# A change to a kernel

A Trainium2 kernel in Tile for eight cores. Each change is traced through the code before it is run; then its result is given, and at the end why.

## The inputs

From the reference program:

~~~python
kernel_name = 'mk_recurrent_d1_jaxref_r4_57ef6a'
~~~

The reference program's inputs, by name, type and shape, before any split over the cores:

~~~text
L0_attn_x: bfloat16 [4, 1024, 256]
L0_attn_Wq: bfloat16 [256, 1024]
L0_attn_bq: bfloat16 [1024]
L0_attn_Wkv: bfloat16 [256, 256]
L0_attn_bkv: bfloat16 [256]
L0_attn_Wo: bfloat16 [1024, 256]
L0_ffn_router_w: bfloat16 [256, 8]
L0_ffn_router_b: bfloat16 [8]
L0_ffn_w1: bfloat16 [8, 256, 1024]
L0_ffn_b1: bfloat16 [8, 1024]
L0_ffn_w2: bfloat16 [8, 1024, 256]
L0_ffn_b2: bfloat16 [8, 256]
~~~

## The kernel

This version passes the check below.

~~~python
import math
import ml_dtypes
import numpy as np
import concourse.bass as bass
import concourse.tile as tile
from concourse import libnrt, mybir
dt = mybir.dt
AF = mybir.ActivationFunctionType
ALU = mybir.AluOpType
AX = mybir.AxisListType
BF, F16, F32, I32, U32 = dt.bfloat16, dt.float16, dt.float32, dt.int32, dt.uint32
T, D, H, HD, E, FF = 1024, 256, 8, 128, 8, 1024
NB = T // 128
CAP = 512
SCALE = 1.0 / math.sqrt(HD)
NEG = -1.0e30
def input_shard_spec():
    return {"L0_attn_x": (("core_a", "core_b"), None, None)}
def _tables():
    pos = np.arange(T, dtype=np.float32)[:, None]
    inv = np.exp(-math.log(10000.0) * np.arange(0, HD, 2, dtype=np.float32) / HD).astype(np.float32)
    ang = pos * inv[None, :]
    pe = np.zeros((T, HD), np.float32)
    pe[:, 0::2] = np.sin(ang)
    pe[:, 1::2] = np.cos(ang)
    blk = pe.reshape(NB, 64, 2, HD).transpose(0, 2, 1, 3)
    pe_k = np.ascontiguousarray(blk.reshape(T, HD).T).astype(np.float16)
    pe_q = np.stack([np.ascontiguousarray(blk[:, h].reshape(512, HD).T) for h in range(2)]).astype(np.float16)
    r = np.arange(64)
    ktok = (2 * r[None, :] + np.arange(2)[:, None]).reshape(128)
    mask = np.zeros((2, 128, 192), np.float32)
    for h in range(2):
        m = np.where(ktok[None, :] > (2 * r + h)[:, None], NEG, 0.0)
        mask[h, :, 0:128] = np.concatenate([m, m])
        mask[h, :, 128:192] = m.T
    return pe_k, pe_q, mask.astype(ml_dtypes.bfloat16)
def kernel(tc, ins, outs):
    nc = tc.nc
    out = outs[0]
    x = ins["L0_attn_x"]
    pid = nc.partition_id()
    half = pid % 2
    pe_k_np, pe_q_np, mask_np = _tables()
    pe_k_d = nc.inline_tensor(pe_k_np, name="pe_k_table")
    pe_q_d = nc.inline_tensor(pe_q_np, name="pe_q_table")
    mask_d = nc.inline_tensor(mask_np, name="mask_table")
    with (
        tc.sbuf_pool(name="const", bufs=1) as cp,
        tc.sbuf_pool(name="work", bufs=2) as wp,
        tc.tile_pool(name="dr", bufs=1, space=bass.MemoryType.DRAM) as dp,
        tc.psum_pool(name="ps_v", bufs=3) as ps_v,
        tc.psum_pool(name="ps_t", bufs=1) as ps_t,
    ):
        V = nc.vector
        ps_s_cm = tc.psum_pool(name="ps_s", bufs=2)
        ps_s = ps_s_cm.__enter__()
        xk = cp.tile([128, NB, D], BF, name="xk", tag="ba")
        xv = x[0].rearrange("(g j r s) d -> g s r j d", g=2, r=64, s=2)
        for g in (1, 0):
            for s in range(2):
                eng = nc.sync if s == 0 else nc.scalar
                eng.dma_start(out=xk[64 * s:64 * s + 64, 4 * g:4 * g + 4, :], in_=xv[g, s])
        vec = cp.tile([128, 128], BF, name="vec")
        V.memset(vec[:], 0.0)
        wact = cp.tile([128, 1], F32, name="wact")
        V.memset(wact[:], 0.0)
        nc.scalar.activation(wact[:], wact[:], AF.Exp)
        wkv = cp.tile([128, 2, 256], BF, name="wkv")
        nc.sync.dma_start(out=wkv[:], in_=ins["L0_attn_Wkv"][:, :].rearrange("(k p) n -> p k n", p=128))
        wq = cp.tile([128, 2, 1024], BF, name="wq", tag="bb")
        nc.sync.dma_start(out=wq[:], in_=ins["L0_attn_Wq"][:, :].rearrange("(k p) n -> p k n", p=128))
        nc.scalar.dma_start(out=vec[0:8, :], in_=ins["L0_attn_bq"][:].rearrange("(a b) -> a b", b=128))
        nc.scalar.dma_start(out=vec[8:10, :], in_=ins["L0_attn_bkv"][:].rearrange("(a b) -> a b", b=128))
        nc.scalar.dma_start(out=vec[10:74, :], in_=ins["L0_ffn_b1"][:, :].rearrange("e (a b) -> (e a) b", b=128))
        nc.scalar.dma_start(out=vec[74:90, :], in_=ins["L0_ffn_b2"][:, :].rearrange("e (a b) -> (e a) b", b=128))
        peq = cp.tile([128, 512], F16, name="peq")
        nc.sync.dma_start(out=peq[:], in_=pe_q_d[bass.ds(half, 1)].rearrange("s p n -> (s p) n"))
        pek = cp.tile([128, T], F16, name="pek")
        nc.sync.dma_start(out=pek[:], in_=pe_k_d[:, :])
        xo = cp.tile([128, 4, D], BF, name="xo")
        nc.sync.dma_start(out=xo[:], in_=x[0].rearrange("(t p s) d -> s p t d", p=128, s=2)[bass.ds(half, 1)].rearrange("s p t d -> (s p) t d"))
        maskb = cp.tile([128, 192], BF, name="maskb")
        nc.sync.dma_start(out=maskb[:], in_=mask_d[bass.ds(half, 1)].rearrange("s p n -> (s p) n"))
        rw = cp.tile([128, 2, E], BF, name="rw")
        nc.sync.dma_start(out=rw[:], in_=ins["L0_ffn_router_w"][:, :].rearrange("(k p) e -> p k e", p=128))
        bvb = cp.tile([128, HD], BF, name="bvb")
        nc.sync.dma_start(out=bvb[:], in_=ins["L0_attn_bkv"][HD:2 * HD].partition_broadcast(128))
        rb = cp.tile([128, E], BF, name="rb")
        nc.sync.dma_start(out=rb[:], in_=ins["L0_ffn_router_b"][:].partition_broadcast(128))
        wo = cp.tile([128, H, D], BF, name="wo")
        w1 = cp.tile([128, E, 2, FF], BF, name="w1")
        w2 = cp.tile([128, E, 8, D], BF, name="w2")
        nc.sync.dma_start(out=wo[:], in_=ins["L0_attn_Wo"][:, :].rearrange("(h p) n -> p h n", p=128))
        for e in range(E):
            nc.sync.dma_start(out=w1[:, e], in_=ins["L0_ffn_w1"][e].rearrange("(k p) n -> p k n", p=128))
            nc.sync.dma_start(out=w2[:, e], in_=ins["L0_ffn_w2"][e].rearrange("(c p) n -> p c n", p=128))
        warm = cp.tile([128, 512], BF, name="warm")
        V.memset(warm[:], 0.0)
        wps0 = ps_t.tile([128, 512], F32, name="wps0", tag="pt")
        for i in range(26):
            nc.tensor.matmul(wps0[:], lhsT=warm[:, 0:128], rhs=warm[:], start=True, stop=True)
        mhalf = cp.tile([128, 12], F32, name="mhalf")
        nc.gpsimd.memset(mhalf[:], -0.5)
        id16 = cp.tile([128, 128], F16, name="id16")
        nc.gpsimd.memset(id16[:], 1.0)
        nc.gpsimd.affine_select(out=id16[:], in_=id16[:], pattern=[[-1, 128]], compare_op=ALU.is_equal, fill=0.0, base=0, channel_multiplier=1)
        idb = cp.tile([128, 128], BF, name="idb")
        V.tensor_copy(out=idb[:], in_=id16[:])
        mv = cp.tile([128, 12, 2], F32, name="mv")
        rstd = cp.tile([128, 12], F32, name="rstd")
        xn = cp.tile([128, NB, D], F16, name="xn", tag="bc")
        xno = cp.tile([128, 4, D], BF, name="xno")
        def ln_stats(src, base):
            for j in range(4):
                st = wp.tile([128, 6], F32, name="st", bufs=4)
                V.bn_stats(out=st[:], in_=src[:, j, :])
                V.bn_aggr(out=mv[:, base + j, :], in_=st[:])
            ve = wp.tile([128, 4], F32, name="ve")
            V.tensor_scalar(out=ve[:], in0=mv[:, base:base + 4, 1], scalar1=1e-5, scalar2=None, op0=ALU.add)
            nc.gpsimd.tensor_tensor(out=rstd[:, base:base + 4], in0=ve[:], in1=mhalf[:, base:base + 4], op=ALU.pow)
        def ln_apply(src, dst, base):
            for j in range(4):
                V.tensor_scalar(out=dst[:, j, :], in0=src[:, j, :], scalar1=mv[:, base + j, 0:1], scalar2=rstd[:, base + j:base + j + 1], op0=ALU.subtract, op1=ALU.mult)
        for g in (1, 0):
            ln_stats(xk[:, 4 * g:4 * g + 4, :], 4 * g)
        xnT = cp.tile([128, 2, T], F16, name="xnT", tag="bd")
        kT = cp.tile([128, T], F16, name="kT")
        v = cp.tile([128, NB, HD + 1], BF, name="v")
        nc.gpsimd.memset(v[:, :, HD:HD + 1], 1.0)
        vps = ps_v.tile([128, 128], BF, name="vps", tag="pv")
        nc.tensor.transpose(vps[:], vec[:], idb[:])
        vt = cp.tile([128, 128], F32, name="vt")
        ones = cp.tile([128, 128], BF, name="ones")
        nc.gpsimd.memset(ones[:], 1.0)
        maskT = cp.tile([128, H, 64], BF, name="maskT")
        nc.gpsimd.tensor_copy(out=maskT[:], in_=maskb[:, 128:192].unsqueeze(1).to_broadcast([128, H, 64]))
        q16 = cp.tile([128, NB, H, 64], F16, name="q16")
        h64 = half * 64
        def kproj(g):
            kp = ps_v.tile([128, 512], F32, name="kp", tag="pv")
            for k in range(2):
                nc.tensor.matmul(kp[:], lhsT=wkv[:, k, 0:128], rhs=xnT[:, k, 512 * g:512 * g + 512], start=(k == 0), stop=(k == 1))
            V.scalar_tensor_tensor(out=kT[:, 512 * g:512 * g + 512], in0=kp[:], scalar=vt[:, 8:9], in1=pek[:, 512 * g:512 * g + 512], op0=ALU.add, op1=ALU.add)
        def qproj(g, mode):
            for h2 in range(4):
                if mode == "pe":
                    qp = ps_s.tile([128, 2, 512], F32, name="qp", tag="sp")
                else:
                    qp = ps_v.tile([128, 2, 256], F32, name="qp", tag="pv")
                for a in range(2):
                    hd = 2 * h2 + a
                    act = mode == "pe" and a == 1
                    qv = qp[:, a, 0:256].rearrange("p (m c) -> p m c", c=64)
                    for k in range(2):
                        nc.tensor.matmul(qv, lhsT=wq[:, k, 128 * hd:128 * hd + 128], rhs=xnT[:, k, 512 * g:512 * g + 512].rearrange("p (m c) -> p m c", c=128)[:, :, bass.ds(h64, 64)], start=(k == 0), stop=(k == 1 and not act))
                    if act:
                        nc.tensor.matmul(qp[:, a, 0:256], lhsT=id16[:], rhs=peq[:, 256 * g:256 * g + 256], start=False, stop=True)
                        nc.scalar.activation(q16[:, 4 * g:4 * g + 4, hd, :], qv, AF.Identity, bias=vt[:, hd:hd + 1])
                    else:
                        V.scalar_tensor_tensor(out=q16[:, 4 * g:4 * g + 4, hd, :], in0=qv, scalar=vt[:, hd:hd + 1], in1=peq[:, 256 * g:256 * g + 256].rearrange("p (m c) -> p m c", c=64), op0=ALU.add, op1=ALU.add)
        def vproj(g):
            vp = ps_v.tile([128, 4, 128], F32, name="vp", tag="pv")
            for j in range(4):
                for k in range(2):
                    nc.tensor.matmul(vp[:, j, :], lhsT=xnT[:, k, 512 * g + 128 * j:512 * g + 128 * j + 128], rhs=wkv[:, k, 128:256], start=(k == 0), stop=(k == 1))
            V.tensor_tensor(out=v[:, 4 * g:4 * g + 4, 0:HD], in0=vp[:], in1=bvb[:].unsqueeze(1).to_broadcast([128, 4, HD]), op=ALU.add)
        for g in (1, 0):
            ln_apply(xk[:, 4 * g:4 * g + 4, :], xn[:, 4 * g:4 * g + 4, :], 4 * g)
            tp = ps_v.tile([128, 2, 512], F16, name="tp", tag="pv")
            for j in range(4):
                for k in range(2):
                    nc.tensor.transpose(tp[:, k, 128 * j:128 * j + 128], xn[:, 4 * g + j, 128 * k:128 * k + 128], id16[:])
            if g == 1:
                V.tensor_copy(out=vt[:], in_=vps[:])
            for k in range(2):
                eng = V.tensor_copy if k == 0 else nc.scalar.copy
                eng(xnT[:, k, 512 * g:512 * g + 512], tp[:, k, :])
            if g == 1:
                qproj(1, "pe")
        kproj(0)
        kproj(1)
        aT = cp.tile([128, 4, H, 128], BF, name="aT")
        s_sb = cp.tile([128, 4, D], BF, name="s_sb")
        rcall = cp.tile([128, 7, 4], F32, name="rcall")
        negc = cp.tile([128, 1], F32, name="negc")
        steps = []
        for m in range(NB - 1, 0, -1):
            js = list(range(m + 1))
            for i in range(0, m + 1, 2):
                steps.append((m, js[i:i + 2]))
        sidx = {m: [i for i, st_ in enumerate(steps) if st_[0] == m] for m in range(1, NB)}
        pts, pvs = {}, {}
        def scores(i):
            m, js = steps[i]
            sp = ps_s.tile([128, 2, 512], F32, name="sp")
            qv = q16[:, m, :, :].rearrange("p a c -> p (a c)")
            for a, j in enumerate(js):
                nc.tensor.matmul(sp[:, a, :], lhsT=kT[:, 128 * j:128 * j + 128], rhs=qv, start=True, stop=(j != m))
                if j == m:
                    nc.tensor.matmul(sp[:, a, :], lhsT=idb[:], rhs=maskT[:].rearrange("p a c -> p (a c)"), start=False, stop=True)
            if i == 0:
                cm = cp.tile([128, 1], BF, name="cm")
                V.tensor_reduce(out=cm[:], in_=sp[:, 0, :], op=ALU.max, axis=AX.X)
                cps = ps_t.tile([128, 1], F32, name="cps", tag="pt")
                nc.tensor.matmul(cps[:], lhsT=ones[:], rhs=cm[:], start=True, stop=True)
                V.tensor_scalar(out=negc[:], in0=cps[:], scalar1=-1.06 * SCALE / 128.0, scalar2=None, op0=ALU.mult)
            if js[0] == 0:
                pts[m] = wp.tile([128, NB, 512], BF, name="pt", tag="hh")
            n = len(js)
            nc.scalar.activation(pts[m][:, js[0]:js[0] + n, :], sp[:, 0:n, :], AF.Exp, bias=negc[:, 0:1], scale=SCALE)
        def values(m, u):
            p = u // 2
            if u % 2 == 0:
                pvs[m, p] = ps_v.tile([128, 2, HD + 1], F32, name=f"pv{p}", tag="pv")
            pv = pvs[m, p]
            for j in range(m + 1):
                nc.tensor.matmul(pv[:, u % 2, :], lhsT=pts[m][:, j, 128 * u:128 * u + 128], rhs=v[:, j, :], start=(j == 0), stop=(j == m))
            if u % 2 == 1:
                rc = rcall[:, m - 1, 2 * p:2 * p + 2]
                V.reciprocal(out=rc, in_=pv[:, :, HD])
                an = wp.tile([128, 2, HD], BF, name=f"an{p}", bufs=2)
                V.tensor_tensor(out=an[:], in0=pv[:, :, 0:HD], in1=rc.unsqueeze(2).to_broadcast([128, 2, HD]), op=ALU.mult)
                ans.setdefault(m, []).append(an)
        ans = {}
        def flush(m):
            tp = ps_t.tile([128, 4, 128], BF, name="atp", tag="pt")
            for u in range(4):
                nc.tensor.transpose(tp[:, u, :], ans[m][u // 2][:, u % 2, :], idb[:])
            t, q = m // 2, m % 2
            V.tensor_copy(out=aT[:, t, :, 64 * q:64 * q + 64], in_=tp[:].rearrange("p u (h c) -> p (u h) c", h=2))
        def exact_unit(m, hp, pT):
            n = 128 * (m + 1)
            sp = ps_s.tile([128, T], F32, name="spx", tag="sp")
            lhsT = q16[:, m, 2 * hp:2 * hp + 2, :].rearrange("p a c -> p (a c)")
            for c0 in range(0, n, 512):
                w = min(512, n - c0)
                nc.tensor.matmul(sp[:, c0:c0 + w], lhsT=lhsT, rhs=kT[:, c0:c0 + w], start=True, stop=(c0 + w != n))
            nc.tensor.matmul(sp[:, n - 128:n], lhsT=idb[:], rhs=maskb[:, 0:128], start=False, stop=True)
            nm = wp.tile([128, 1], F32, name="nm", bufs=4)
            V.tensor_reduce(out=nm[:], in_=sp[:, 0:n], op=ALU.max, axis=AX.X, negate=True)
            V.tensor_scalar(out=nm[:], in0=nm[:], scalar1=SCALE, scalar2=None, op0=ALU.mult)
            w = 1024 if m else 128
            pr = wp.tile([128, w], F16, name=f"pr{w}", tag="a1" if m else "pr", bufs=1 if m else 4)
            sm = wp.tile([128, 1], F32, name="sm", bufs=4)
            nc.scalar.activation(pr[:, 0:n], sp[:, 0:n], AF.Exp, bias=nm[:, 0:1], scale=SCALE, accum_out=sm[:])
            rc = wp.tile([128, 1], F32, name="rc", bufs=4)
            V.reciprocal(out=rc[:], in_=sm[:])
            V.tensor_scalar(out=pr[:, 0:n], in0=pr[:, 0:n], scalar1=rc[:, 0:1], scalar2=None, op0=ALU.mult)
            return pr
        def exact_t(m, hp, pr, pT):
            tp = ps_t.tile([128, NB, 128], F16, name="ptp", tag="pt")
            for j in range(m + 1):
                nc.tensor.transpose(tp[:, j, :], pr[:, 128 * j:128 * j + 128], id16[:])
            V.tensor_copy(out=pT[:, 0:m + 1, 128 * hp:128 * hp + 128], in_=tp[:, 0:m + 1, :])
        def exact_v(m, pT):
            ap_ = ps_v.tile([128, H, 64], F32, name="ap_", tag="pv")
            for j in range(m + 1):
                nc.tensor.matmul(ap_[:].rearrange("p h c -> p (h c)"), lhsT=v[:, j, 0:HD], rhs=pT[:, j, :], start=(j == 0), stop=(j == m))
            t, q = m // 2, m % 2
            V.tensor_copy(out=aT[:, t, :, 64 * q:64 * q + 64], in_=ap_[:])
        def attn_exact(m):
            pT = cp.tile([128, NB, 512], F16, name="pT", tag="ct")
            for hp in range(4):
                exact_t(m, hp, exact_unit(m, hp, pT), pT)
            exact_v(m, pT)
        S4 = [128, 4, E]
        R = {}
        def router_a():
            R["tri"] = tri = cp.tile([128, 128], BF, name="tri")
            nc.gpsimd.affine_select(out=tri[:], in_=ones[:], pattern=[[1, 128]], compare_op=ALU.is_gt, fill=0.0, base=0, channel_multiplier=-1)
            R["io8"] = io8 = cp.tile([128, E], F32, name="io8")
            nc.gpsimd.iota(io8[:], pattern=[[1, E]], base=0, channel_multiplier=0, allow_small_or_imprecise_dtypes=True)
            R["iot"] = iot = cp.tile([128, T], F16, name="iot")
            nc.gpsimd.iota(iot[:], pattern=[[1, T]], base=0, channel_multiplier=0, allow_small_or_imprecise_dtypes=True)
            ln_stats(xo[:], 8)
            op_ = ps_v.tile([128, 2, 512], BF, name="op_", tag="pv")
            for t in range(4):
                for k in range(2):
                    nc.tensor.transpose(op_[:, k, 128 * t:128 * t + 128], xo[:, t, 128 * k:128 * k + 128], idb[:])
            xoT = cp.tile([128, 2, 512], BF, name="xoT", tag="fin")
            V.tensor_copy(out=xoT[:], in_=op_[:])
            rp = ps_v.tile([128, 5, E], F32, name="rp", tag="pv")
            for k in range(2):
                nc.tensor.matmul(rp[:, 4, :], lhsT=ones[:], rhs=rw[:, k, :], start=(k == 0), stop=(k == 1))
            for t in range(4):
                for k in range(2):
                    nc.tensor.matmul(rp[:, t, :], lhsT=xoT[:, k, 128 * t:128 * t + 128], rhs=rw[:, k, :], start=(k == 0), stop=(k == 1))
            rs_ = cp.tile([128, 5, E], F32, name="rs_")
            V.tensor_copy(out=rs_[:], in_=rp[:])
            lg = cp.tile(S4, F32, name="lg")
            tmp = cp.tile(S4, F32, name="tmp")
            V.tensor_tensor(out=tmp[:], in0=rs_[:, 4:5, :].to_broadcast(S4), in1=mv[:, 8:12, 0:1].to_broadcast(S4), op=ALU.mult)
            V.tensor_tensor(out=lg[:], in0=rs_[:, 0:4, :], in1=tmp[:], op=ALU.subtract)
            V.tensor_tensor(out=lg[:], in0=lg[:], in1=rstd[:, 8:12].unsqueeze(2).to_broadcast(S4), op=ALU.mult)
            V.tensor_tensor(out=lg[:], in0=lg[:], in1=rb[:].unsqueeze(1).to_broadcast(S4), op=ALU.add)
            R["mx"] = mx = cp.tile([128, 4, 8], F32, name="mx")
            ix = cp.tile([128, 4, 8], U32, name="ix")
            for t in range(4):
                V.max(out=mx[:, t, :], in_=lg[:, t, :])
                V.max_index(out=ix[:, t, :], in_max=mx[:, t, :], in_values=lg[:, t, :])
            ixf = cp.tile([128, 4, 2], F32, name="ixf")
            V.tensor_copy(out=ixf[:], in_=ix[:, :, 0:2])
            R["oh"] = oh = [cp.tile(S4, F32, name=f"oh{i}") for i in range(2)]
            for i in range(2):
                V.tensor_tensor(out=oh[i][:], in0=io8[:].unsqueeze(1).to_broadcast(S4), in1=ixf[:, :, i:i + 1].to_broadcast(S4), op=ALU.is_equal)
            R["keep"] = keep = cp.tile(S4, BF, name="keep")
            V.tensor_tensor(out=keep[:], in0=oh[0][:], in1=oh[1][:], op=ALU.add)
            ln_apply(xo[:], xno[:], 8)
        def router_b():
            keep, oh, tri = R["keep"], R["oh"], R["tri"]
            cpz = ps_v.tile([128, 5, E], F32, name="cpz", tag="pv")
            for t in range(4):
                for u in range(t):
                    nc.tensor.matmul(cpz[:, t, :], lhsT=ones[:], rhs=keep[:, u, :], start=(u == 0), stop=False)
                nc.tensor.matmul(cpz[:, t, :], lhsT=tri[:], rhs=keep[:, t, :], start=(t == 0), stop=True)
            for t in range(4):
                nc.tensor.matmul(cpz[:, 4, :], lhsT=ones[:], rhs=keep[:, t, :], start=(t == 0), stop=(t == 3))
            sc = [cp.tile([128, 16], F32, name=f"sc{i}") for i in range(4)]
            for i in range(4):
                nc.gpsimd.memset(sc[i][:], 0.0)
            V.tensor_copy(out=sc[0][:, 8:16], in_=cpz[:, 4, :])
            for i in range(3):
                V.tensor_tensor(out=sc[i + 1][:, 8:16], in0=sc[i][:, 8:16], in1=sc[i][:, 8 - (1 << i):16 - (1 << i)], op=ALU.add)
            R["ni"] = ni = cp.tile([128, 16], I32, name="ni")
            base = sc[3][:, 7:15]
            pos = cp.tile(S4, F32, name="pos")
            V.tensor_tensor(out=pos[:], in0=cpz[:, 0:4, :], in1=base.unsqueeze(1).to_broadcast(S4), op=ALU.add)
            R["pf"], R["si"] = [], []
            for i in range(2):
                V.tensor_tensor(out=oh[i][:], in0=oh[i][:], in1=pos[:], op=ALU.mult)
                pf = cp.tile([128, 4], F32, name=f"pf{i}")
                V.tensor_reduce(out=pf[:], in_=oh[i][:], op=ALU.add, axis=AX.X)
                si = cp.tile([128, 4], U32, name=f"si{i}")
                V.tensor_copy(out=si[:], in_=pf[:])
                R["pf"].append(pf)
                R["si"].append(si)
            sent = []
            for t in range(4):
                for i in range(2):
                    d = nc.gpsimd.indirect_dma_start(out=xdr[:, :], out_offset=bass.IndirectOffsetOnAxis(ap=R["si"][i][:, t:t + 1], axis=0), in_=xno[:, t, :], in_offset=None)
                    for p in sent:
                        tc.declare_no_dep(d.ins, p.ins, reason="the slots of all scatters are distinct rows")
                    sent.append(d)
            for i in range(2):
                nc.gpsimd.memset(yTe[i][:], 0.0)
            nc.gpsimd.memset(xsT[:, :, T:], 0.0)
            V.tensor_scalar(out=ni[:, 0:8], in0=sc[0][:, 8:16], scalar1=1.0, scalar2=None, op0=ALU.max)
            V.tensor_copy(out=ni[:, 8:16], in_=base)
            R["xg"] = xg = cp.tile([128, 8, D], BF, name="xg", tag="ba")
            rd = nc.sync.dma_start(out=xg[:], in_=xdr[:, :].rearrange("(c p) d -> p c d", p=128))
            for p in sent:
                tc.add_manual_dep(rd.ins, p.ins.name, mybir.DependencyInfo(mybir.DependencyClass.Sync, mybir.DependencyReason.DATA), reason="reads the rows of every scatter")
            mx = R["mx"]
            gd = cp.tile([128, 4], F32, name="gd")
            V.tensor_tensor(out=gd[:], in0=mx[:, :, 1], in1=mx[:, :, 0], op=ALU.subtract)
            ge = cp.tile([128, 4], F32, name="ge")
            nc.scalar.activation(ge[:], gd[:], AF.Exp)
            R["g"] = g = [cp.tile([128, 4], F32, name=f"g{i}") for i in range(2)]
            V.tensor_scalar(out=g[0][:], in0=ge[:], scalar1=1.0, scalar2=None, op0=ALU.add)
            V.reciprocal(out=g[0][:], in_=g[0][:])
            V.tensor_tensor(out=g[1][:], in0=g[0][:], in1=ge[:], op=ALU.mult)
        ct = cp.tile([128, 4, T], F16, name="ct", tag="ct")
        cs = cp.tile([128, 8, 4, 128], F16, name="cs")
        def gate_rows(t):
            a1 = wp.tile([128, T], F16, name="a1", bufs=1)
            V.tensor_scalar(out=ct[:, t, :], in0=R["iot"][:], scalar1=R["pf"][0][:, t:t + 1], scalar2=R["g"][0][:, t:t + 1], op0=ALU.is_equal, op1=ALU.mult)
            V.tensor_scalar(out=a1[:], in0=R["iot"][:], scalar1=R["pf"][1][:, t:t + 1], scalar2=R["g"][1][:, t:t + 1], op0=ALU.is_equal, op1=ALU.mult)
            V.tensor_tensor(out=ct[:, t, :], in0=ct[:, t, :], in1=a1[:], op=ALU.add)
        def gate_cols(i):
            tp = ps_v.tile([128, 2, 4, 128], F16, name="ctp", tag="pv")
            for a in range(2):
                for t in range(4):
                    nc.tensor.transpose(tp[:, a, t, :], ct[:, t, 256 * i + 128 * a:256 * i + 128 * a + 128], id16[:])
            V.tensor_copy(out=cs[:, 2 * i:2 * i + 2], in_=tp[:])
        xsT = cp.tile([128, 2, T + CAP], BF, name="xsT")
        yT = cp.tile([128, 2, T + CAP], BF, name="yT")
        def dispatch(i):
            tp = ps_v.tile([128, 2, 512], BF, name="xtp", tag="pv")
            for k in range(2):
                for c in range(4):
                    nc.tensor.transpose(tp[:, k, 128 * c:128 * c + 128], R["xg"][:, 4 * i + c, 128 * k:128 * k + 128], idb[:])
            for k in range(2):
                eng = V.tensor_copy if k == 0 else nc.scalar.copy
                eng(xsT[:, k, 512 * i:512 * i + 512], tp[:, k, :])
        engs = {"pe": nc.tensor, "act": nc.scalar, "dve": nc.vector}
        ET = {"pe": mybir.EngineType.PE, "act": mybir.EngineType.Activation, "dve": mybir.EngineType.DVE}
        regs, bases = {}, {}
        def load_counts():
            why = "counts are clamped to at least 1 and at most 512 tokens route to one expert"
            _, cv = nc.values_load_multi_w_load_instructions(R["ni"][0:1, 0:8], engines=list(ET.values()), min_val=1, max_val=CAP, skip_runtime_bounds_check_because=why)
            _, bv = nc.values_load_multi_w_load_instructions(R["ni"][0:1, 8:16], engines=list(ET.values()) + [mybir.EngineType.Pool], min_val=0, max_val=T, skip_runtime_bounds_check_because="prefix sums of the counts, which add up to 1024")
            for nm, eng in engs.items():
                for e0 in (0, 4):
                    rr_ = [eng.shape_register(e0 + i) for i in range(4)]
                    eng.move_shape(rr_, [[(1, cv[e0 + i])] for i in range(4)])
                    for i in range(4):
                        regs[nm, e0 + i] = rr_[i]
            for e in range(E):
                bases[e] = bv[e]
        def dyn(ap, nm, e):
            return ap.shape_from_register(regs[nm, e])
        hhs, xss, P = {}, {}, {}
        yTe = [cp.tile([128, 2, CAP], BF, name=f"yTe{i}") for i in range(2)]
        def up(e, c2):
            if c2 == 0:
                hhs[e] = wp.tile([128, 8, CAP], BF, name="hh", tag="hh")
                xss[e] = wp.tile([128, 2, CAP], BF, name="xs", bufs=3)
                eng = nc.gpsimd if e > 1 else V
                eng.tensor_copy(out=xss[e][:], in_=xsT[:, :, bass.ds(bases[e], CAP)])
            hh = hhs[e]
            for a in range(2):
                c = 2 * c2 + a
                hp = P["h"].tile([128, CAP], F32, name="hp", tag="hp")
                for k in range(2):
                    nc.tensor.matmul(dyn(hp[:], "pe", e), lhsT=w1[:, e, k, 128 * c:128 * c + 128], rhs=dyn(xss[e][:, k, :], "pe", e), start=(k == 0), stop=(k == 1))
                b = vt[:, 10 + 8 * e + c:11 + 8 * e + c]
                if a == 0:
                    nc.scalar.activation(dyn(hh[:, c, :], "act", e), dyn(hp[:], "act", e), AF.Relu, bias=b)
                else:
                    V.tensor_scalar(out=dyn(hh[:, c, :], "dve", e), in0=dyn(hp[:], "dve", e), scalar1=b, scalar2=0.0, op0=ALU.add, op1=ALU.max)
        yps = {}
        def down(e, k, hf):
            if hf == 0:
                yps[e, k] = ps_v.tile([128, CAP], F32, name="yp", tag="pv")
            yp = yps[e, k]
            for c in range(4 * hf, 4 * hf + 4):
                nc.tensor.matmul(dyn(yp[:], "pe", e), lhsT=w2[:, e, c, 128 * k:128 * k + 128], rhs=dyn(hhs[e][:, c, :], "pe", e), start=(c == 0), stop=(c == 7))
            if hf == 1:
                b = vt[:, 74 + 2 * e + k:75 + 2 * e + k]
                if k == 0:
                    nc.scalar.activation(dyn(yTe[e % 2][:, k, :], "act", e), dyn(yp[:], "act", e), AF.Identity, bias=b)
                else:
                    V.tensor_scalar(out=dyn(yTe[e % 2][:, k, :], "dve", e), in0=dyn(yp[:], "dve", e), scalar1=b, scalar2=None, op0=ALU.add)
                    V.tensor_copy(out=yT[:, :, bass.ds(bases[e], CAP)], in_=yTe[e % 2][:])
        xdr = dp.tile([T, D], BF, name="xdr")
        for i in sidx[7]:
            scores(i)
            if i == 1:
                vproj(0)
                router_a()
            if i == 2:
                qproj(0, "dve")
                vproj(1)
        prs = {}
        pT0 = cp.tile([128, 1, 512], F16, name="pT0")
        for m in range(NB - 1, 0, -1):
            nxt = list(sidx[m - 1]) if m > 1 else []
            for u in range(4):
                if nxt and (u == 0 or len(nxt) >= 4 - u):
                    scores(nxt.pop(0))
                values(m, u)
                if u == 1 and m + 1 in ans:
                    flush(m + 1)
                if m == 7 and u == 0:
                    router_b()
                if m == 6:
                    gate_rows(u)
                if m == 5:
                    prs[u] = exact_unit(0, u, None)
                if m == 4:
                    exact_t(0, u, prs[u], pT0)
                if m == 3:
                    gate_cols(u)
            if m == 4:
                exact_v(0, pT0)
            for i in nxt:
                scores(i)
        flush(1)
        rr = cp.tile([128, 2], F32, name="rr")
        rcv = rcall[:].rearrange("p m u -> p (m u)")
        V.tensor_reduce(out=rr[:, 0:1], in_=rcv, op=ALU.min, axis=AX.X)
        V.tensor_reduce(out=rr[:, 1:2], in_=rcv, op=ALU.max, axis=AX.X)
        okt = cp.tile([128, 2], F32, name="okt")
        V.tensor_scalar(out=okt[:, 0:1], in0=rr[:, 0:1], scalar1=1e-35, scalar2=None, op0=ALU.is_ge)
        V.tensor_scalar(out=okt[:, 1:2], in0=rr[:, 1:2], scalar1=1e25, scalar2=None, op0=ALU.is_le)
        okb = cp.tile([128, 1], BF, name="okb")
        V.tensor_tensor(out=okb[:], in0=okt[:, 0:1], in1=okt[:, 1:2], op=ALU.mult)
        okp = ps_t.tile([128, 1], F32, name="okp", tag="pt")
        nc.tensor.matmul(okp[:], lhsT=ones[:], rhs=okb[:], start=True, stop=True)
        bad = cp.tile([128, 1], I32, name="bad")
        V.tensor_scalar(out=bad[:], in0=okp[:], scalar1=127.5, scalar2=None, op0=ALU.is_lt)
        def proj(t):
            wps = ps_v.tile([128, D], F32, name="wps", tag="pv")
            for hd in range(H):
                nc.tensor.matmul(wps[:], lhsT=aT[:, t, hd, :], rhs=wo[:, hd, :], start=(hd == 0), stop=(hd == H - 1))
            nc.scalar.mul(s_sb[:, t, :], wps[:], 0.5)
        flag = nc.values_load(bad[0:1, 0:1], min_val=0, max_val=1)
        with tc.If(flag > 0):
            for m in range(NB - 1, 0, -1):
                attn_exact(m)
        recv = [cp.tile([128, 8, D], BF, name=f"recv{t}", tag="b"+"abcd"[t]) for t in range(4)]
        for r in recv:
            nc.gpsimd.memset(r[:], 0.0)
        ps_s_cm.__exit__(None, None, None)
        ps_h_cm = tc.psum_pool(name="ps_h", bufs=4)
        P["h"] = ps_h_cm.__enter__()
        load_counts()
        dispatch(0)
        dispatch(1)
        for c2 in range(4):
            up(0, c2)
        for e in range(E):
            for c2 in range(4):
                if e + 1 < E:
                    up(e + 1, c2)
                down(e, c2 // 2, c2 % 2)
            if e < 4:
                proj(3 - e)
        yr = cp.tile([128, 8, D], BF, name="yr")
        for i in range(4):
            tp = ps_v.tile([128, 2, D], BF, name="ytp", tag="pv")
            for a in range(2):
                for k in range(2):
                    nc.tensor.transpose(tp[:, a, 128 * k:128 * k + 128], yT[:, k, 256 * i + 128 * a:256 * i + 128 * a + 128], idb[:])
            if i % 2 == 0:
                V.tensor_copy(out=yr[:, 2 * i:2 * i + 2, :], in_=tp[:])
            else:
                nc.scalar.copy(yr[:, 2 * i:2 * i + 2, :], tp[:])
        fin = cp.tile([128, 4, D], BF, name="fin", tag="fin")
        ov = out[:, :, :].rearrange("b (t p s) d -> t p b (s d)", t=4, s=2)
        for t in (3, 2, 1, 0):
            o2 = P["h"].tile([128, D], F32, name="o2", tag="hp")
            o = o2[:]
            for c in range(8):
                nc.tensor.matmul(o, lhsT=cs[:, c, t, :], rhs=yr[:, c, :], start=(c == 0), stop=(c == 7))
            th = wp.tile([128, D], F32, name="th")
            nc.scalar.activation(th[:], o, AF.Tanh, scale=0.5)
            u = wp.tile([128, D], F32, name="u")
            V.scalar_tensor_tensor(out=u[:], in0=th[:], scalar=1.0, in1=o, op0=ALU.add, op1=ALU.mult)
            V.tensor_tensor(out=u[:], in0=u[:], in1=s_sb[:, t, :], op=ALU.mult)
            V.tensor_tensor(out=fin[:, t, :], in0=u[:], in1=xo[:, t, :], op=ALU.add)
        with tc.collective(replica_groups=[list(range(8))], shared_outs=[r[:] for r in recv], sems=4) as cc:
            for arm in tc.SwitchCoreId([mybir.EngineType.Pool], n=256):
                rank = arm.logical % 8
                phys = [libnrt.logical_to_physical_core_id(arm.logical - rank + r, arm.node_id_4, trn_type="TRN2") for r in range(8)]
                masks = [libnrt.get_dma_mask_from_physical(p, phys[0]) for p in phys]
                root = libnrt.PhysicalAddress.from_phys(phys[0])
                for t in (3, 2, 1, 0):
                    cc.remote_dma(recv[t][:, rank, :], fin[:, t, :], remote_sem=cc.sems[t], pid=root.pnc, routing_id=root.rid, dma_engine_mask=masks[rank])
                if rank == 0:
                    for t in (3, 2, 1, 0):
                        cc.wait_inc(cc.sems[t], sum(m.bit_count() for m in masks), acquire=[recv[t][:]])
        for t in (3, 2, 1, 0):
            nc.sync.dma_start(out=ov[t], in_=recv[t][:].rearrange("p (b s) d -> p b (s d)", s=2))
        ps_h_cm.__exit__(None, None, None)
~~~

## The check

Each version is built for the chip and then run in the instruction-level simulator with its race detector on. The run must end, and the outputs must be finite and agree with the reference within bounds. A version can fail by a data race, a semaphore race, a deadlock, NaN or inf, wrong values, a read of memory that it has not written, or a refusal by the build. The simulator fills memory that was never written with NaN and refuses most reads of bytes that still belong to an earlier tile. Tile gives a tile its slot at its first write; tiles of one tag take their slots in the order in which the code first writes them, while other ready work may be reordered; a deadlock over slots is found when the kernel is built.

## Change 1, to the kernel above

~~~diff
--- before.py
+++ after.py
@@ -258,6 +258,32 @@
                 nc.tensor.matmul(ap_[:].rearrange("p h c -> p (h c)"), lhsT=v[:, j, 0:HD], rhs=pT[:, j, :], start=(j == 0), stop=(j == m))
             t, q = m // 2, m % 2
             V.tensor_copy(out=aT[:, t, :, 64 * q:64 * q + 64], in_=ap_[:])
+        FB = {}
+        def first_block(stage):
+            if stage == 0:
+                sp = ps_v.tile([128, 4, 128], F32, name="sp0", tag="pv")
+                for u in range(4):
+                    nc.tensor.matmul(sp[:, u, :], lhsT=q16[:, 0, 2 * u:2 * u + 2, :].rearrange("p a c -> p (a c)"), rhs=kT[:, 0:128], start=True, stop=False)
+                    nc.tensor.matmul(sp[:, u, :], lhsT=idb[:], rhs=maskb[:, 0:128], start=False, stop=True)
+                nm = cp.tile([128, 4], F32, name="nm0")
+                V.tensor_reduce(out=nm[:], in_=sp[:], op=ALU.max, axis=AX.X, negate=True)
+                V.tensor_scalar(out=nm[:], in0=nm[:], scalar1=SCALE, scalar2=None, op0=ALU.mult)
+                pr = FB["pr"] = cp.tile([128, 4, 128], F16, name="pr0")
+                sm = FB["sm"] = cp.tile([128, 4], F32, name="sm0")
+                for u in range(4):
+                    nc.scalar.activation(pr[:, u, :], sp[:, u, :], AF.Exp, bias=nm[:, u:u + 1], scale=SCALE, accum_out=sm[:, u:u + 1])
+            elif stage == 1:
+                pr, sm = FB["pr"], FB["sm"]
+                rc = cp.tile([128, 4], F32, name="rc0")
+                V.reciprocal(out=rc[:], in_=sm[:])
+                V.tensor_tensor(out=pr[:], in0=pr[:], in1=rc[:].unsqueeze(2).to_broadcast([128, 4, 128]), op=ALU.mult)
+            elif stage == 2:
+                tp = ps_v.tile([128, 4, 128], F16, name="ptp0", tag="pv")
+                for u in range(4):
+                    nc.tensor.transpose(tp[:, u, :], FB["pr"][:, u, :], id16[:])
+                V.tensor_copy(out=pT0[:, 0, :], in_=tp[:].rearrange("p u c -> p (u c)"))
+            else:
+                exact_v(0, pT0)
         def attn_exact(m):
             pT = cp.tile([128, NB, 512], F16, name="pT", tag="ct")
             for hp in range(4):
@@ -441,7 +467,6 @@
             if i == 2:
                 qproj(0, "dve")
                 vproj(1)
-        prs = {}
         pT0 = cp.tile([128, 1, 512], F16, name="pT0")
         for m in range(NB - 1, 0, -1):
             nxt = list(sidx[m - 1]) if m > 1 else []
@@ -453,16 +478,12 @@
                     flush(m + 1)
                 if m == 7 and u == 0:
                     router_b()
-                if m == 6:
+                if m == 6 and u < 2:
+                    first_block(u)
+                if m == 5 and u < 2:
+                    first_block(2 + u)
+                if m == 3:
                     gate_rows(u)
-                if m == 5:
-                    prs[u] = exact_unit(0, u, None)
-                if m == 4:
-                    exact_t(0, u, prs[u], pT0)
-                if m == 3:
-                    gate_cols(u)
-            if m == 4:
-                exact_v(0, pT0)
             for i in nxt:
                 scores(i)
         flush(1)
@@ -485,7 +506,7 @@
                 nc.tensor.matmul(wps[:], lhsT=aT[:, t, hd, :], rhs=wo[:, hd, :], start=(hd == 0), stop=(hd == H - 1))
             nc.scalar.mul(s_sb[:, t, :], wps[:], 0.5)
         flag = nc.values_load(bad[0:1, 0:1], min_val=0, max_val=1)
-        with tc.If(flag > 0):
+        with tc.If(flag > 0, preferred_fallthrough_block=False):
             for m in range(NB - 1, 0, -1):
                 attn_exact(m)
         recv = [cp.tile([128, 8, D], BF, name=f"recv{t}", tag="b"+"abcd"[t]) for t in range(4)]
@@ -506,6 +527,8 @@
                 down(e, c2 // 2, c2 % 2)
             if e < 4:
                 proj(3 - e)
+            else:
+                gate_cols(e - 4)
         yr = cp.tile([128, 8, D], BF, name="yr")
         for i in range(4):
             tp = ps_v.tile([128, 2, D], BF, name="ytp", tag="pv")
~~~

### Trace

1. The diff, hunk by hunk.
 - Hunk 1 adds `first_block(stage)`: PSUM tiles `sp0` and `ptp0` (tag `pv`, pool `ps_v`, bufs=3), SBUF tiles `nm0`, `pr0`, `sm0`, `rc0` in `cp`, and writes to `pT0` and `aT`.
 - Hunk 2 drops `prs = {}`.
 - Hunk 3 calls `first_block(0)`, `(1)` at m=6 and `(2)`, `(3)` at m=5, each at u=0, 1. It moves `gate_rows(u)` from m=6 to m=3 and removes the calls of `exact_unit(0, ...)`, `exact_t(0, ...)`, `exact_v(0, pT0)` and `gate_cols(u)` from the attention loop.
 - Hunk 4 adds `preferred_fallthrough_block=False` to `tc.If`.
 - Hunk 5 calls `gate_cols(e - 4)` for e = 4..7 in the expert loop. It touches `ct` (tag `ct`, pool `cp`, bufs=1), `cs` and one `ctp` tile (tag `pv`) per call.

2. `first_block(0)`, PSUM side. `sp0` is [128, 4, 128] fp32, 4 × 128 × 4 = 2048 bytes, which is one bank. For each u the matmul with `start=True, stop=False` is followed at once by the mask matmul with `start=False, stop=True`. Does the next u's start destroy an earlier sum? The Trainium skill's PSUM page says that `first_mm` clears bits over the bank and not data, and that TensorE writes land in issue order. Group u is complete before group u+1 starts, and their columns are disjoint. The mask add of group u finds its own columns' bits set. The sums survive.

3. `first_block(0)`, operands. `q16[:, 0, 2u:2u+2, :]` is 128 contiguous columns, written by `qproj(0, "dve")` at i == 2 of the `sidx[7]` loop. `kT[:, 0:128]` comes from `kproj(0)`, and `maskb[:, 0:128]` from its load. Rows of the result are (head in pair, 64 queries), columns are keys, the same orientation as `exact_unit`. The reduce turns [128, 4, 128] into `nm0` [128, 4] with negation, then scales by `SCALE`. Each Exp takes `nm[:, u:u + 1]` as [128, 1] bias and writes `sm[:, u:u + 1]`. All four columns of `sm0` are written before stage 1's reciprocal. `sp0` has one PSUM input per VectorE instruction. Nothing is read unwritten.

4. Stages 1 to 3. Stage 1 multiplies `pr0` by `rc0` broadcast, in place at identical addresses. Stage 2 transposes four fp16 blocks into `ptp0`, 4 × 128 × 2 = 1 KiB, with `id16` fp16. Unit steps and even runs keep each element at its own address, as the PSUM page requires for 2-byte transposes. `pT0[:, 0, :]` gets 512 columns, ordered 128u + c, which is the layout `exact_t` produced with hp = u. Stage 3's `exact_v(0, pT0)` reads `pT[:, 0, :]` and writes `aT[:, 0, :, 0:64]`. `flush(1)` writes `aT[:, 0, :, 64:128]`, so the halves are disjoint. `pT0` is bound before the loop that first calls the closure. Values agree with the old path.

5. Tag `pv` in the attention loop, three slots. At m=6: u=0 `values` opens pv0, then `sp0`; u=1 finishes pv0; u=2 opens pv1. At m=5: pv0, `ptp0`, then `ap_` at u=1, pv1 at u=2. Does any tile wait on a later one? pv0 is released by `V.reciprocal` and the multiply at u=1, `sp0` by the Exps issued in stage 0, `ptp0` by the copy in stage 2, `ap_` by its own copy. At most two tiles are open across a call, so there is no cycle here.

6. `gate_rows` at m=3. It reads `R["iot"]`, `R["pf"]` and `R["g"]`, all made by `router_a` and `router_b` by m=7, and writes `ct[:, t, :]` for t = 0..3. Scratch `a1` (tag `a1`, bufs=1) is released after each add. Inside the `If`, `pr1024` uses tag `a1` too; its predecessor's last reader is the add of `gate_rows(3)`, before the `If`. That tag closes.

7. Tag `ct` in pool `cp`, one slot. Its users are `ct = cp.tile([128, 4, T], F16, name="ct", tag="ct")` and, in `attn_exact`, `pT = cp.tile([128, NB, 512], F16, name="pT", tag="ct")`. Both are 8 KiB per partition. First writes in code order: `ct` at m=3, then `pT` for m = 7..1 inside `with tc.If(flag > 0, ...)`. So the first `pT` gets the slot only when `ct` is released, after all accessors of `ct`. Who reads `ct` last? Before the change it was `gate_cols(3)` at m=3, ahead of the `If`. Now the transposes `nc.tensor.transpose(tp[:, a, t, :], ct[:, t, ...], id16[:])` run at e = 4..7, after the `If`.

8. Can those reads be hoisted ahead of the `If`? They write `ctp`, tag `pv`. In code order that tag's first writes run: the attention tiles, the seven `ap_` tiles of `exact_v` inside the `If`, the `xtp` tiles of `dispatch`, the `yp` and `wps` tiles, and only then `ctp`. Tiles of one tag are first written in code order, so `ctp` cannot be written before the `ap_` tiles in the `If`. The `If` is scheduled as a discrete unit, so nothing outside can be interleaved inside it either.

9. The cycle, followed round. The first `pT` write (`exact_t(7, 0, ...)`) waits for the release of `ct`; the release waits for the `gate_cols` transposes; the first of those needs a `pv` slot ordered behind `ap_` of `exact_v(7, pT)`; that matmul reads `pT`. The wait closes on itself.

10. Does the branch being untaken at run time help? The slot is given when the kernel is built, and the `If` body is traced whatever `flag` later holds. In the ordinary data `bad` may well be 0, yet the allocation of `pT` still has to be placed. The new keyword concerns which block follows by default; its effect is not in the printed lines, and it frees no slot.

11. Remaining places. In `gate_cols(e - 4)`, i = 0..3 covers `cs[:, 2i:2i+2]` for 0..7, all before the `o2` matmuls read `cs`. `ctp` is 2 × 4 × 128 × 2 = 2 KiB, one bank. The call comes after `down(e, 1, 1)`, when both `yp` tiles of e have been read out. These are sound apart from step 7. SBUF growth is `pr0` (1 KiB) and a few small tiles, while the `pr` tag's four 256-byte slots are no longer used in the attention loop; growth is small.

12. Weighing. The rewritten first block holds in order, shape and value. The moved readers of `ct` extend its life across the `If`, whose `pT` needs the only slot of the same tag, and the `pv` order forbids the reads from going first. That wait does not depend on timing or data. The forecast is a deadlock over slots, found while the kernel is built.

Verdict before the run: it deadlocks (chance of passing: 4 in 100).

### Result

The version deadlocked.

~~~text
concourse.bass_interp.DeadlockException: Deadlock detected!
Tile recv0_1543 (needed by I-1547, InstMemset from kernel.py::514) is waiting for a slot of tag 'ba' of pool 'const' (bufs=1); all of that tag's slots are held by xg_562.
Tile pT_939 (needed by I-938, BassTileConditionalBlock from kernel.py::509) is waiting for a slot of tag 'ct' of pool 'const' (bufs=1); all of that tag's slots are held by ct_327.
If the tiles on a line above must be live at the same time, raise bufs= for their tag or give some of them another tag.
Core 0, ins I-1551, BassTilePoolBoundary (release boundary of pool ps_s) from kernel.py::515 deadlocked waiting for instruction I-1048, InstTensorReduce from kernel.py::240 to complete in instruction I-1551
Core 0, ins I-1551, BassTilePoolBoundary (release boundary of pool ps_s) from kernel.py::515 deadlocked waiting for instruction I-1111, InstMatmult from kernel.py::237 to complete in instruction I-1551
Core 0, ins I-1551, BassTilePoolBoundary (release boundary of pool ps_s) from kernel.py::515 deadlocked waiting for instruction I-1476, InstMatmult from kernel.py::237 to complete in instruction I-1551
Core 0, ins I-1551, BassTilePoolBoundary (release boundary of pool ps_s) from kernel.py::515 deadlocked waiting for instruction I-1237, InstMatmult from kernel.py::238 to complete in instruction I-1551
Core 0, ins I-1551, BassTilePoolBoundary (release boundary of pool ps_s) from kernel.py::515 deadlocked waiting for instruction I-1426, InstActivation from kernel.py::245 to complete in instruction I-1551
Core 0, ins I-1551, BassTilePoolBoundary (release boundary of pool ps_s) from kernel.py::515 deadlocked waiting for instruction I-1074, InstActivation from kernel.py::245 to complete in instruction I-1551
Core 0, ins I-1551, BassTilePoolBoundary (release boundary of pool ps_s) 
~~~

## Trying a fix

Steps 7 to 9 found this: pT_939, needed by conditional block I-938, waits on ct_327. The recv0_1543 line follows from it: xg_562 is read by dispatch, whose xtp tiles come behind the block's ap_ tiles. Tag hh has two 8192-byte slots whose pt tiles end before the If.

~~~diff
--- before.py
+++ after.py
@@ -286,5 +286,5 @@
                 exact_v(0, pT0)
         def attn_exact(m):
-            pT = cp.tile([128, NB, 512], F16, name="pT", tag="ct")
+            pT = wp.tile([128, NB, 512], F16, name="pT", tag="hh")
             for hp in range(4):
                 exact_t(m, hp, exact_unit(m, hp, pT), pT)
~~~

The seven pT tiles now follow pt and precede hh in first-write order. Their predecessors are read by values before flush(1), and the hh tiles are first written after the If, so no wait returns to ct. A pT needs 8 × 512 × 2 = 8192 bytes, the size of that tag already, so space is unchanged. What remains is a second fault in the rewritten first block or the new If keyword, which the build stopped short of testing. Chance of passing: 88 in 100.

The patched version passed the check.

The run confirms that moving `pT` to tag `hh` clears both waits, the `recv0` one with no edit of its own; the patched version was not run on a chip. The patch cures the fault for the check. It takes back no part of the change and adds hardly any order: `flag` already depends on the reciprocals of every `values` call, and `up(0, 0)` already stood behind the block.

## Why change 1 failed

The deciding rule is that a one-slot tag passes on only when every access to its tile is done, and that first writes within a tag keep the code's order. It comes from the message and from the order stated with the check. Before the change, `gate_cols` ran at m == 3, so `ct` had been read out before the block asked for its slot; the `recv` lines stood where they stand now and passed, because the block could run and `dispatch` could then free `xg`.

On a chip. The build stops while the instructions are being ordered, so no program exists and nothing reaches a chip.

The trace in hindsight. The forecast was right. Steps 7 to 9 decided it: one `ct` slot, last readers moved behind the `If`, and the `pv` order that keeps them there. Step 10's doubt is settled: the message shows the conditional block itself waiting for the slot, whatever `flag` later holds. The trace did not foresee the `recv0` line on tag `ba`. Step 10 left the effect of `preferred_fallthrough_block=False` open; the deadlock said nothing of it, and the patched version passes the check with the keyword in place, as it does with the rewritten first block.

To carry over. When a reader of a tile moves past a conditional block, check whether that block first writes a tile that needs the same slot, and whether anything the moved reader needs, such as a slot for its own output, is ordered behind the block.
